# Scatter of the partial last token tile through spare rows, and earlier placement of the next-to-last routing batch

A Trainium2 kernel in raw Bass, reviewed for correctness before it was run.

## The reference

~~~python
import numpy as np
import jax
import jax.numpy as jnp
def _softmax(x, axis=-1):
    return jax.nn.softmax(x, axis=axis)
def _gelu(x):
    return jax.nn.gelu(x, approximate=True)
def _silu(x):
    return jax.nn.silu(x)
def _sigmoid(x):
    return jax.nn.sigmoid(x)
def _layernorm(x, axis=-1, eps=1e-05):
    m = jnp.mean(x, axis=axis, keepdims=True)
    v = jnp.var(x, axis=axis, keepdims=True)
    return (x - m) / jnp.sqrt(v + eps)
def _scatter_add(tgt, idx, src, axis=0):
    return tgt.at[idx].add(src)
def _segment_sum(src, seg, n):
    return jax.ops.segment_sum(src, seg, n)
kernel_name = 'mk_gnn_ffn_d1_gnn_r32_8581ef'
def setup_inputs(seed: int=0):
    np.random.seed(seed)
    _w = jnp.asarray
    def _rec_inputs():
        import jax
        import jax.numpy as jnp
        _gk = jax.random.key(seed)
        x = -0.0003713 + 1 * jax.random.normal(jax.random.fold_in(_gk, 1), (3125, 256), jnp.float32)
        src = jax.random.randint(jax.random.fold_in(_gk, 2), (50000,), 0, 3125, jnp.int32)
        dst = jax.random.randint(jax.random.fold_in(_gk, 3), (50000,), 0, 3125, jnp.int32)
        _o = jnp.argsort(dst, stable=True)
        src = src[_o]
        dst = dst[_o]
        return (x, src, dst)
    x, src, dst = _rec_inputs()
    def _L0_gnn_setup():
        import jax, jax.numpy as jnp
        import numpy as np
        N = 50000
        E = 12500
        D_IN = 256
        D_HID = 256
        D_OUT = 256
        def _sage_conv(x, edge_index, W_l, W_r, b):
            src, dst = (edge_index[0], edge_index[1])
            msgs = x[src]
            agg_sum = jax.ops.segment_sum(msgs, dst, num_segments=x.shape[0])
            deg = jax.ops.segment_sum(jnp.ones((edge_index.shape[1],), x.dtype), dst, num_segments=x.shape[0])
            agg = agg_sum / jnp.maximum(deg, 1.0)[:, None]
            return agg @ W_l + x @ W_r + b
        key = jax.random.key(seed)
        ks = jax.random.split(key, 8)
        x = jax.random.normal(ks[0], (N, D_IN), dtype=jnp.float32)
        edge_index = jax.random.randint(ks[1], (2, E), 0, N, dtype=jnp.int64)
        def glorot(k, fan_in, fan_out):
            lim = float(np.sqrt(6.0 / (fan_in + fan_out)))
            return jax.random.uniform(k, (fan_in, fan_out), jnp.float32, -lim, lim)
        return {'x': x, 'edge_index': edge_index, 'W1_l': glorot(ks[2], D_IN, D_HID), 'W1_r': glorot(ks[3], D_IN, D_HID), 'b1': jnp.zeros((D_HID,), jnp.float32), 'W2_l': glorot(ks[4], D_HID, D_OUT), 'W2_r': glorot(ks[5], D_HID, D_OUT), 'b2': jnp.zeros((D_OUT,), jnp.float32)}
    _L0_gnn_all = _L0_gnn_setup()
    _L0_gnn_in = {k: v for k, v in _L0_gnn_all.items() if k in ('W1_l', 'W1_r', 'b1', 'W2_l', 'W2_r', 'b2')}
    del _L0_gnn_all
    def _L0_ffn_setup():
        import jax, jax.numpy as jnp
        import numpy as np
        NUM_EXPERTS = 8
        TOP_K = 2
        B, S, D = (8, 256, 256)
        def _moe(tokens, router_w, w1, b1, w2, b2):
            N = tokens.shape[0]
            E = router_w.shape[0]
            logits = tokens.astype(jnp.float32) @ router_w.astype(jnp.float32).T
            probs = jax.nn.softmax(logits, axis=-1)
            rw, re = jax.lax.top_k(probs, TOP_K)
            if TOP_K > 1:
                rw = rw / jnp.maximum(rw.sum(-1, keepdims=True), 1e-12)
            rw = rw.astype(tokens.dtype)
            combine = jnp.zeros((N, E), tokens.dtype).at[jnp.arange(N)[:, None], re].set(rw)
            out = tokens
            for e in range(E):
                h = jax.nn.gelu(tokens @ w1[e] + b1[e], approximate=False)
                y = h @ w2[e] + b2[e]
                out = out + combine[:, e:e + 1] * y
            return out
        key = jax.random.key(seed)
        ks = jax.random.split(key, 4)
        scale = 1.0 / np.sqrt(D).astype(np.float32)
        return {'input_embeddings': jax.random.normal(ks[0], (B, S, D), jnp.float32), 'router_w': jax.random.normal(ks[1], (NUM_EXPERTS, D), jnp.float32) * scale, 'w1': jax.random.normal(ks[2], (NUM_EXPERTS, D, D), jnp.float32) * scale, 'b1': jnp.zeros((NUM_EXPERTS, D), jnp.float32), 'w2': jax.random.normal(ks[3], (NUM_EXPERTS, D, D), jnp.float32) * scale, 'b2': jnp.zeros((NUM_EXPERTS, D), jnp.float32)}
    _L0_ffn_all = _L0_ffn_setup()
    _L0_ffn_in = {k: v for k, v in _L0_ffn_all.items() if k in ('router_w', 'w1', 'b1', 'w2', 'b2')}
    del _L0_ffn_all
    return {'x': x, 'src': src, 'dst': dst, 'L0_gnn_W1_l': _L0_gnn_in['W1_l'], 'L0_gnn_W1_r': _L0_gnn_in['W1_r'], 'L0_gnn_b1': _L0_gnn_in['b1'], 'L0_gnn_W2_l': _L0_gnn_in['W2_l'], 'L0_gnn_W2_r': _L0_gnn_in['W2_r'], 'L0_gnn_b2': _L0_gnn_in['b2'], 'L0_ffn_router_w': _L0_ffn_in['router_w'], 'L0_ffn_w1': _L0_ffn_in['w1'], 'L0_ffn_b1': _L0_ffn_in['b1'], 'L0_ffn_w2': _L0_ffn_in['w2'], 'L0_ffn_b2': _L0_ffn_in['b2']}
def reference(x, src, dst, L0_gnn_W1_l, L0_gnn_W1_r, L0_gnn_b1, L0_gnn_W2_l, L0_gnn_W2_r, L0_gnn_b2, L0_ffn_router_w, L0_ffn_w1, L0_ffn_b1, L0_ffn_w2, L0_ffn_b2):
    import jax
    import jax.numpy as jnp
    def _L0_gnn_ref(x, edge_index, W1_l, W1_r, b1, W2_l, W2_r, b2):
        import jax, jax.numpy as jnp
        import numpy as np
        N = 50000
        E = 12500
        D_IN = 256
        D_HID = 256
        D_OUT = 256
        def _sage_conv(x, edge_index, W_l, W_r, b):
            src, dst = (edge_index[0], edge_index[1])
            msgs = x[src]
            agg_sum = jax.ops.segment_sum(msgs, dst, num_segments=x.shape[0])
            deg = jax.ops.segment_sum(jnp.ones((edge_index.shape[1],), x.dtype), dst, num_segments=x.shape[0])
            agg = agg_sum / jnp.maximum(deg, 1.0)[:, None]
            return agg @ W_l + x @ W_r + b
        h = _sage_conv(x, edge_index, W1_l, W1_r, b1)
        h = jax.nn.relu(h)
        out = _sage_conv(h, edge_index, W2_l, W2_r, b2)
        return out
    def _L0_ffn_ref(input_embeddings, router_w, w1, b1, w2, b2):
        import jax, jax.numpy as jnp
        import numpy as np
        NUM_EXPERTS = 8
        TOP_K = 2
        B, S, D = (8, 256, 256)
        def _moe(tokens, router_w, w1, b1, w2, b2):
            N = tokens.shape[0]
            E = router_w.shape[0]
            logits = tokens.astype(jnp.float32) @ router_w.astype(jnp.float32).T
            probs = jax.nn.softmax(logits, axis=-1)
            rw, re = jax.lax.top_k(probs, TOP_K)
            if TOP_K > 1:
                rw = rw / jnp.maximum(rw.sum(-1, keepdims=True), 1e-12)
            rw = rw.astype(tokens.dtype)
            combine = jnp.zeros((N, E), tokens.dtype).at[jnp.arange(N)[:, None], re].set(rw)
            out = tokens
            for e in range(E):
                h = jax.nn.gelu(tokens @ w1[e] + b1[e], approximate=False)
                y = h @ w2[e] + b2[e]
                out = out + combine[:, e:e + 1] * y
            return out
        b, s, d = input_embeddings.shape
        tokens = input_embeddings.reshape(b * s, d)
        return _moe(tokens, router_w, w1, b1, w2, b2).reshape(b, s, d)
    edge_index = jnp.stack([src, dst])
    x = x + _L0_gnn_ref(_layernorm(x, axis=-1), edge_index, L0_gnn_W1_l, L0_gnn_W1_r, L0_gnn_b1, L0_gnn_W2_l, L0_gnn_W2_r, L0_gnn_b2)
    x = x + _L0_ffn_ref(_layernorm(x, axis=-1)[None], L0_ffn_router_w, L0_ffn_w1, L0_ffn_b1, L0_ffn_w2, L0_ffn_b2)[0]
    return x
_drawn_inputs = setup_inputs
def setup_inputs(seed=0):
    import zlib
    import numpy as np
    out = dict(_drawn_inputs(seed))
    spreads = {'L0_gnn_b1': (0.0, 0.1),
     'L0_gnn_b2': (0.0, 0.1),
     'L0_ffn_b1': (0.0, 0.378),
     'L0_ffn_b2': (0.0, 0.1)}
    factors = {}
    for name, (base, spread) in spreads.items():
        noise = np.random.default_rng([zlib.crc32(name.encode()), seed]).standard_normal(out[name].shape)
        drawn = base * np.exp(spread * noise) if base else spread * noise
        out[name] = jnp.asarray(drawn.astype(out[name].dtype))
    for name, factor in factors.items():
        out[name] = (out[name] * factor).astype(out[name].dtype)
    return out
~~~

## The kernel before

This version passed the check below.

Parts that the change does not touch are left out, as marked.

~~~python
from contextlib import ExitStack
import concourse.bass as bass
from concourse import mybir
F32 = mybir.dt.float32
F16 = mybir.dt.float16
I32 = mybir.dt.int32
U32 = mybir.dt.uint32
ALU = mybir.AluOpType
ACT = mybir.ActivationFunctionType
AX = mybir.AxisListType
RMAX = bass.bass_isa.ReduceOp.max
P = 128
EPS = 1e-5
EXPONENT_AT = 23
def build(nc, x, src, dst, w1l, w1r, b1, w2l, w2r, b2, router_w, ew1, eb1, ew2, eb2, out):
    N, D = x.shape
    E = src.shape[0]
    KD = D // P
    NT = -(-N // P)
    LAST = N - (NT - 1) * P
    WD = 5
    KEYS = NT * WD
    GW = 8
    HALF = 2
    OF_BANK = 4
    NW = NT * P // WD
    NGROUP = NW // GW
    WPP = P
    NG = NW // WPP
    PARTS = ((0, 3), (3, NG))
    NEED = [-(-(t + 1) * P // (GW * WD)) for t in range(NT)]
    LEAD = 2
    FIRST_GROUPS = NEED[LEAD - 1]
    X_PARTS = ((0, 2), (2, 6), (6, 12), (12, 18), (18, NT - 1), (NT - 1, NT))
    LN_PARTS = ((0, 2), (2, 6), (6, 12), (12, 18), (18, NT))
    DEG_AT = 400
    RUN = 125
    FIRSTS = 4
    CHUNK = FIRSTS * RUN
    NCH = E // CHUNK
    ALL_COLS = 400
    ALL_ROWS = E // ALL_COLS
    AC = NT * P + GW * WD
    SPARE_AT = NT * P
    NE = router_w.shape[0]
    TOPK = 2
    BATCH = 4
    FIRST_OF = (0, 4, 8, 12, 16, 20, 23)
    NB = len(FIRST_OF)
    IN_BATCH = [b - a for a, b in zip(FIRST_OF, FIRST_OF[1:] + (NT,))]
    KEPT = 2 * BATCH
    LAST_AT = (NB - 1) * BATCH + IN_BATCH[-1] - 1
    SUMS = 4
    PAIR = 2 * P
    REGION = N + PAIR + (-(N + PAIR)) % 16
    MAX_PAIRS = (TOPK * N) // PAIR + NE
    UNITS = 4
    MIN_ROUNDS = -(-TOPK * N // (PAIR * UNITS))
    MAX_ROUNDS = -(-MAX_PAIRS // UNITS)
    NTAB = UNITS * MAX_ROUNDS + 4
    MID_BATCH = 3
    XW = D + 8
    COEF, CHOSEN, NODE_ID = D, D + TOPK, D + 2 * TOPK
    FILL_ROWS = 2048
    XS_ROWS = -(-(NE * REGION + PAIR) // (FILL_ROWS // 2)) * (FILL_ROWS // 2)
    FILLS = -(-XS_ROWS // FILL_ROWS)
    assert FILLS < NT - 4
    assert NCH <= P and NCH * CHUNK == E and ALL_ROWS <= P and ALL_ROWS * ALL_COLS == E
    assert max(IN_BATCH) <= BATCH and FIRST_OF[-1] + BATCH <= NB * BATCH
    assert NW == NG * WPP and NW * WD == NT * P and NGROUP * GW == NW and NEED[-1] == NGROUP and KEYS <= P and GW == 2 * OF_BANK and OF_BANK % HALF == 0 and OF_BANK * P == 512
    with ExitStack() as ctx:
        def sb(name, shape, dt):
            return ctx.enter_context(nc.sbuf_tensor(name, shape, dt))
        def sem(name):
            return ctx.enter_context(nc.semaphore(name))
        bank = [ctx.enter_context(nc.psum_tensor(f"bank{i}", [P, 512], F32)) for i in range(4, 8)]
        counts_ps = ctx.enter_context(nc.psum_tensor("counts_ps", [P, 4, 512], F32))
        z1_dram = nc.dram_tensor("z1_dram", (NT * P, D), F32, kind="Internal").ap()
        z2_dram = nc.dram_tensor("z2_dram", (NT * P, D), F32, kind="Internal").ap()
        y2_dram = nc.dram_tensor("y2_dram", (NT * P, 2 * D), F16, kind="Internal").ap()
        xs_dram = nc.dram_tensor("xs_dram", (XS_ROWS, XW), F32, kind="Internal").ap()
        pad_dram = nc.dram_tensor("pad_dram", (FILL_ROWS // 16, XW), F32, kind="Internal").ap()
        adj = sb("adj", [P, NT, AC], F16)
# ... lines 84 to 94 left out
        lo_t = sb("lo_t", [P, 2 * ALL_COLS], F16)
        rows = sb("rows", [P, 4 * D], F32)
        xt, nrm, nrm_t, zi = (rows[:, k * D:(k + 1) * D] for k in range(4))
        zt = sb("zt", [P, D], F32)
        yo = sb("yo", [P, 2 * D], F16)
# ... lines 100 to 107 left out
        flag_i = sb("flag_i", [P, 2], I32)
        edge_i = rows[0:ALL_ROWS, 0:ALL_COLS].bitcast(I32)
        edge_lo = rows[0:ALL_ROWS, 2 * D:2 * D + ALL_COLS]
        edge_dst = key_t[0:ALL_ROWS, :].bitcast(F32)
        edge_blk = lo_t[0:ALL_ROWS, :].bitcast(F32)
# ... lines 113 to 117 left out
        STEP = 4
        STEPS = ALL_COLS // STEP
# ... lines 120 to 172 left out
        oh_used = [0]
        def later(shape, dt, flat=onehots, used=oh_used):
            n = 1
            for d in shape:
# ... lines 177 to 184 left out
        def later_h(shape):
            n = shape[0] if len(shape) == 1 else shape[0] * shape[1]
            a = onehots[:, oh_used[0]:oh_used[0] + n]
            oh_used[0] += n + n % 2
            return a if len(shape) == 1 else a.rearrange("p (a b) -> p a b", b=shape[1])
        tok = ([w_flat[:, k * XW:(k + 1) * XW] for k in range(2 * KD - 1)] + [lo_t[:, 0:2 * XW].bitcast(F32)]
               + [later([XW], F32) for _ in range(KEPT - 2 * KD)])
        meta = key_t[:, 2 * NTAB:2 * NTAB + 2 * NB * BATCH * (XW - D)].bitcast(F32).rearrange("p (t c) -> p t c", c=XW - D)
        uo = yo[:, :].bitcast(F32)
        tri = later_h([P])
        ones_h = later_h([P])
        rw_t = later([KD, NE], F32)
        iota_e = later([NE], F32)
        iota_ei = later([NE], I32)
        lg = later([BATCH, NE], F32)
        mx = later([BATCH, NE], F32)
        mix = later([BATCH, NE], U32)
        less = later([BATCH, NE], F32)
        ex = later([BATCH, NE], F32)
        pick = later([BATCH, TOPK], F32)
        mask = later([BATCH * TOPK, NE], F32)
        both = later_h([BATCH, NE])
        pairs_of = later_h([BATCH, NE])
        before = later_h([BATCH + 1, NE])
        esum = later([BATCH], F32)
        resum = later([BATCH], F32)
        prob = later([BATCH, TOPK], F32)
        base_e = later([NE], F32)
        pos = later([BATCH, NE], F32)
        posm = later([BATCH * TOPK, NE], F32)
        slot_f = later([BATCH * TOPK], F32)
        slots = later([NB * BATCH * TOPK], U32)
        node = later([NB * BATCH], F32)
        mid_f = later([2, NE], F32)
        mid_i = later([2, NE], I32)
        mid = later([2, NE], F32)
        b1_t = later([KD, NE], F32)
        assert oh_used[0] <= 2 * GW * (P + KEYS)
        FREE_TILES = 2 * KD * D // P
        ew2_sb, eb2_sb = (adj[:, n * NE:(n + 1) * NE, 0:2 * KD * D].bitcast(F32) for n in range(2))
        assert 2 * NE <= NT and KD == 2
        def ew(of, e, k):
            return of[:, bass.ds(e, 1), k * D:(k + 1) * D].rearrange("p a n -> p (a n)")
        moe_used = [2 * KD * D]
        def expert(shape, dt):
            n = 2
            for d in shape:
                n *= d
            if moe_used[0] % AC == 0:
                moe_used[0] += 2 * KD * D
            if moe_used[0] // AC != (moe_used[0] + n - 1) // AC:
                moe_used[0] = (moe_used[0] // AC + 1) * AC + 2 * KD * D
            assert moe_used[0] % AC + n <= AC
            return later(shape, dt, adj_flat, moe_used)
        def halves(a):
            return a.rearrange("p (h n) -> p h n", h=2)
        xe = [halves(expert([2 * XW], F32)) for _ in range(2)]
        w1_of = [expert([KD, D], F32) for _ in range(2)]
        xe_t = [expert([KD * PAIR], F32) for _ in range(2)]
        ge_t = [expert([KD * PAIR], F32) for _ in range(2)]
        ysum = [halves(expert([2 * D], F32)) for _ in range(2)]
        ye = [halves(expert([2 * D], F32)) for _ in range(UNITS)]
# ... lines 247 to 249 left out
        ids = [expert([2], U32) for _ in range(UNITS)]
        match = [[expert([TOPK], F32) for _ in range(2)] for _ in range(2)]
        tab_c = expert([2 * NTAB], F32)
        tab_id = expert([2 * NTAB], F32)
# ... lines 254 to 282 left out
        S = {n: sem(n) for n in names}
# ... lines 284 to 287 left out
        DIRECT = 2
        CHUNKS = ((0, 5), (5, 10), (10, 15), (15, 20), (20, NT - DIRECT))
        NQ = len(CHUNKS)
# ... lines 291 to 311 left out
        rel_at = (counts_ps[0:RUN, 2, 0:sizes[0]], counts_ps[0:RUN, 2, 0:sizes[1]])
        def tile_rows(ap, t):
            return ap[bass.ds(t * P, P), :]
        def all_z1(engine):
# ... lines 316 to 320 left out
        def _(sp):
# ... lines 322 to 338 left out
            sp.wait_ge(S["pad_ok"], 1)
            sp.dma_start(yx[0:LAST, NT - 1, :], x[(NT - 1) * P:N, :]).then_inc(x1_in[-1], 16)
            for t in range(NT):
                sp.wait_ge(S["z1_in"], t + 1)
# ... lines 343 to 392 left out
            sp.dma_start(zi[:, :], z2_dram[(NT - 1) * P:, :]).then_inc(S["z_in"], 16)
            sp.dma_start(xt[0:LAST, :], x[(NT - 1) * P:N, :]).then_inc(S["x_in"], 16)
            sp.wait_ge(S["u_ready"], NT - 1)
            sp.dma_start(out[(NT - 2) * P:(NT - 1) * P, :], uo).then_inc(S["u_out"], 16)
            sp.wait_ge(S["u_ready"], NT)
            sp.dma_start(out[(NT - 1) * P:, :], uo[0:LAST, :]).then_inc(S["u_out"], 16)
            sp.wait_ge(S["table"], 1)
            rounds = sp.value_load(nround_i[0:1, 0:1], min_val=MIN_ROUNDS, max_val=MAX_ROUNDS)
# ... lines 401 to 414 left out
            for q in range(2):
                sp.wait_ge(scattered[q], 16 * TOPK * len(range(q, NT, 2)))
            load_rows(first_row, 0)
            load_rows(row_of(1), 1)
# ... lines 419 to 438 left out
        def _(pool):
            g = nc.gpsimd
            g.iota(wstart, [[WD, NW]], base=0, channel_multiplier=0).then_inc(S["iota"], 1)
            g.iota(wlo_i, [[WD * WPP, NG]], base=-1, channel_multiplier=WD).then_inc(S["iota"], 1)
            g.iota(iota_4[:, :, :], [[1, P], [0, HALF]], base=1, channel_multiplier=0,
                   allow_small_or_imprecise_dtypes=True).then_inc(S["iota"], 1)
            pool.wait_ge(S["consts"], 1)
            g.affine_select(out=ident[:, :], in_=ident[:, :], compare_op=ALU.not_equal, fill=1.0, base=0,
                            pattern=[[-1, P]], channel_multiplier=1).then_inc(S["iota"], 1)
            def root_of(c):
                at = slice(*LN_PARTS[c])
                pool.wait_ge(S["var1_in"], c + 1)
                g.tensor_tensor(ln_scale[:, at], veps[:, at], minus_half[:, at], ALU.pow).then_inc(S["pool_step"], 1)
                pool.wait_ge(S["pool_step"], c + 1)
                g.tensor_tensor(ln_bias[:, at], ln_scale[:, at], nmean[:, at], ALU.mult).then_inc(S["rstd1_in"], 1)
            def run_gathers(part):
                pool.wait_ge(S["start_ix"], part + 1)
                for k in range(*PARTS[part]):
                    for r, v in ((run_d, runs_dst), (run_s, runs_src)):
                        g.indirect_dma_start(r[:, k, :], None, v,
                                             bass.IndirectOffsetOnAxis(ap=start_u[:, k:k + 1], axis=1)
                                             ).then_inc(run_in[part], 16)
            root_of(0)
            root_of(1)
            pool.wait_ge(S["chunk_ix"], 1)
            for part, (lo, hi) in enumerate(PARTS):
                for k in range(lo, hi):
                    g.indirect_dma_start(crow[:, k, :], None, runs_of_dst,
                                         bass.IndirectOffsetOnAxis(ap=row_u[:, k:k + 1], axis=0)
                                         ).then_inc(chunk_in[part], 16)
            root_of(2)
            run_gathers(0)
            root_of(3)
            run_gathers(1)
            root_of(4)
            pool.wait_ge(S["flag_in"], len(PARTS))
            g.partition_all_reduce(flag_all[:, :], flag[:, :], P, RMAX).then_inc(S["flag_all"], 1)
            pool.wait_ge(S["counted"], NGROUP)
            g.iota(iota_ei, [[1, NE]], base=0, channel_multiplier=0).then_inc(S["iota"], 1)
            g.iota(iota_j, [[1, NTAB]], base=0, channel_multiplier=0).then_inc(S["iota"], 1)
            pool.wait_ge(S["tri_in"], 1)
            g.affine_select(out=node[:, LAST_AT:LAST_AT + 1], in_=node[:, LAST_AT:LAST_AT + 1], compare_op=ALU.is_ge, fill=0.0,
                            base=LAST - 1, pattern=[[0, 1]], channel_multiplier=-1).then_inc(S["iota"], 1)
            g.iota(meta[:, :, NODE_ID - D:NODE_ID - D + 1], [[P, NB * BATCH], [0, 1]], base=0, channel_multiplier=1,
                   allow_small_or_imprecise_dtypes=True).then_inc(S["iota"], 1)
            g.affine_select(out=tri, in_=tri, compare_op=ALU.is_gt, fill=0.0, base=0,
                            pattern=[[1, P]], channel_multiplier=-1).then_inc(S["iota"], 1)
            def root(t):
                pool.wait_ge(S["var_in"], t + 1)
                g.tensor_tensor(stat[:, 8:9], stat[:, 9:10], stat[:, 10:11], ALU.pow).then_inc(S["rstd_in"], 1)
            def scatter(t, j, rows=P):
                pool.wait_ge(S["slots"], j + 1)
                pool.sem_inc(S["pool_held"], 1)
                for k in range(TOPK):
                    g.indirect_dma_start(xs_dram, bass.IndirectOffsetOnAxis(
                        ap=slots[0:rows, t * TOPK + k:t * TOPK + k + 1], axis=0),
                        tok[t % KEPT][0:rows, :], None).then_inc(scattered[t % 2], 16)
                if t > 0:
                    pool.wait_ge(scattered[(t - 1) % 2], ((t - 1) // 2 + 1) * (16 * TOPK))
                    pool.sem_inc(S["tok_free"], 1)
            pool.wait_ge(S["filled"], 16 * FILLS)
            for u in range(UNITS):
                for h in range(2):
                    at = NE * REGION + (2 * u + h) * (PAIR // 8)
                    pool.dma_start(xs_dram[at:at + PAIR // 8, :], pad_dram[0:PAIR // 8, :]).then_inc(ye_out[u], 16)
            pool.sem_inc(S["tok_free"], KEPT)
            to_scatter = [(t0 + q, j) for j, t0 in enumerate(FIRST_OF) for q in range(IN_BATCH[j])]
            for t in range(NT):
                root(t)
                if t >= BATCH + 1:
                    scatter(*to_scatter[t - BATCH - 1])
            for t, j in to_scatter[NT - BATCH - 1:]:
                scatter(t, j, LAST if t == NT - 1 else P)
            pool.wait_ge(S["table"], 1)
            pool.wait_ge(S["u_out"], 16 * NT)
            rounds = pool.value_load(nround_i[0:1, 0:1], min_val=MIN_ROUNDS, max_val=MAX_ROUNDS)
            with pool.Fori(0, rounds) as n:
                for u in range(UNITS):
                    i = n * UNITS + u
                    before_it = pool.value_load(tab_wi[0:1, bass.ds(i, 1)], min_val=0, max_val=MAX_PAIRS)
                    for q in range(UNITS):
                        pool.wait_ge(ye_out[q], (before_it + (UNITS - 1 - q)) // UNITS * 32 + 32)
                    for h in range(2):
                        pool.wait_ge(S["ye_in"], n * (2 * UNITS) + (2 * u + h + 5))
                        pool.sem_inc(S["pool_held"], 1)
                        g.indirect_dma_start(out, bass.IndirectOffsetOnAxis(ap=ids[u][:, h:h + 1], axis=0), ye[u][:, h, :],
                                             None, bounds_check=N - 1, oob_is_err=False, compute_op=ALU.add
                                             ).then_inc(ye_out[u], 16)
        def group_onehots(dve, group, slot):
            if group >= 2:
                dve.wait_ge(S["counted"], group - 1)
# ... lines 530 to 538 left out
        def group_counts(pe, group, slot):
            pe.wait_ge(S["onehot"], group + 1)
            for g in range(GW // HALF):
                stat_g = oh_src[0:RUN, slot, g * HALF * P:(g + 1) * HALF * P].rearrange("p (k w) -> p k w", w=HALF)
                mov_g = oh_key[0:RUN, slot, g * HALF * KEYS:(g + 1) * HALF * KEYS].rearrange("p (k w) -> p k w", w=HALF)
                for h in range(HALF):
                    bank_of, at = divmod(g * HALF + h, OF_BANK)
                    last = nc.tensor.matmul(counts_ps[:, 2 * slot + bank_of, at * P:at * P + KEYS],
                                            stat_g[:, :, h:h + 1].rearrange("p k a -> p (k a)"),
                                            mov_g[:, :, h:h + 1].rearrange("p k a -> p (k a)"), start=True, stop=True)
            last.then_inc(S["counted"], 1)
        def group_keep(act, group, at):
            act.wait_ge(S["counted"], group + 1)
            nc.scalar.activation(
                adj[:, :, bass.ds(at, GW * WD)].rearrange("p b (h d) -> p b h d", d=WD),
                counts_ps[:, 2 * (group % 2):2 * (group % 2) + 2, :].rearrange("p g (w c) -> p (g w) c", w=OF_BANK)
                [:, :, 0:KEYS].rearrange("p h (b d) -> p b h d", d=WD),
                ACT.Copy).then_inc(S["adj_in"], 1)
        @block.vector
        def _(dve):
            v = nc.vector
            count = [0]
            base = [0]
            def link(ins):
                count[0] += 1
                ins.then_inc(chain, 1)
                dve.wait_ge(chain, base[0] + count[0])
            v.memset(ident[:, :], 0.0).then_inc(S["consts"], 1)
            v.memset(one_h[:, :], 1.0)
# ... lines 568 to 651 left out
            link(v.tensor_copy(dchunk_f, dchunk))
            dve.wait_ge(S["iota"], 3)
            for j in range(FIRSTS):
                last = v.tensor_scalar(below[:, j, :], wstart, dchunk_f[:, j * RUN:j * RUN + 1], None, ALU.is_gt)
# ... lines 656 to 734 left out
            with dve.If(dve.value_load(flag_i[0:1, 0:1], min_val=0, max_val=1) == 1):
                n = [0]
                def then(ins, at=0):
                    n[0] += 1
                    ins.then_inc(S["all_keys"], 1)
                    dve.wait_ge(S["all_keys"], at + n[0])
                dve.wait_ge(S["projected"], NT)
                all_z1(dve)
# ... lines 743 to 790 left out
            def phase2_split(t):
                if t == 0:
                    all_z1(dve)
                else:
                    dve.wait_ge(S["y2_out"], 32 * t)
                split_y(t + NT, (yo[:, 0:D], yo[:, D:2 * D]), s2, b2b[:, :])
# ... lines 797 to 804 left out
                    phase2_split(t - 2)
                for group in groups[1:]:
                    group_onehots(dve, group, group % 2)
                root_rows(t)
            hidden_rows(NT - 1)
            dve.wait_ge(S["y2_out"], 32 * (NT - DIRECT))
            for t, root_to in zip(range(NT - DIRECT, NT), (zt[:, :], uo)):
                split_y(t + NT, yrow(t), s2, b2b[:, :], root_to)
            dve.wait_ge(S["counted"], NGROUP)
            dve.wait_ge(S["projected"], 2 * NT)
            link(v.memset(node, 0.0))
            for j, n in enumerate(IN_BATCH):
                last = v.memset(node[:, j * BATCH:j * BATCH + n], 1.0)
            link(last)
            v.memset(before[:, 0:1, :], 0.0)
            v.memset(ones_h, 1.0)
            v.memset(meta, 0.0)
            v.memset(tri, 1.0).then_inc(S["tri_in"], 1)
            dve.wait_ge(S["iota"], 9)
            link(v.tensor_copy(iota_e, iota_ei))
            link(v.tensor_scalar(base_e, iota_e, float(REGION), None, ALU.mult))
            link(v.tensor_scalar(rdeg[:, :], rdeg[:, :], i2, None, ALU.mult))
            dve.sem_inc(S["sums_free"], 1)
            def x2_and_norm(t):
                s, k, alone = (t + 2) % SUMS, t % KEPT, t == 0
                dve.wait_ge(S["z_in"], 16 * (t + 1 + NT))
                dve.wait_ge(S["x_in"], 16 * (t + 1))
                if alone:
                    dve.wait_ge(S["z2_last"], 16 * DIRECT)
                else:
                    dve.wait_ge(S["u_ready"], t)
                v.tensor_tensor(zt[:, :], zi[:, :], xt[:, :], ALU.add).then_inc(S["zx_taken"], 1)
                dve.wait_ge(S["zx_taken"], t + 1)
                dve.wait_ge(S["agg"], t + 1 + NT)
                d = rdeg[:, bass.ds(t, 1)]
                link(v.scalar_tensor_tensor(zt[:, :], counts_ps[:, s, 0:D], d, zt[:, :], ALU.mult, ALU.add))
                v.scalar_tensor_tensor(zt[:, :], counts_ps[:, s, D:2 * D], d, zt[:, :], ALU.mult, ALU.add
# ... lines 842 to 848 left out
                dve.wait_ge(S["rstd_in"], t + 1)
                v.tensor_scalar(tok[k][:, 0:D], zt[:, :], stat[:, 6:7], stat[:, 8:9], ALU.subtract, ALU.mult
                                ).then_inc(S["normed"], 1)
                dve.wait_ge(S["normed"], t + 1 + NT)
                if not alone:
                    dve.wait_ge(S["u_out"], t * 16)
                v.tensor_tensor(uo, zt[:, :], tok[k][:, 0:D], ALU.add).then_inc(S["u_ready"], 1)
            def each(a, n):
                return a.rearrange("p (t a) -> p t a", a=1).to_broadcast((P, a.shape[1], n))
            def choose(j):
                dve.wait_ge(S["logits"], FIRST_OF[j] + IN_BATCH[j])
                v.tensor_copy(lg, bank[1][:, 0:BATCH * NE].rearrange("p (t e) -> p t e", e=NE)
                              ).then_inc(S["logits_in"], 1)
# ... lines 862 to 870 left out
                link(last)
                link(v.tensor_copy(pick, mix[:, :, 0:TOPK]))
                v.tensor_copy(meta[:, FIRST_OF[j]:FIRST_OF[j] + BATCH, CHOSEN - D:NODE_ID - D], pick)
                link(v.tensor_tensor(mask, iota_e.rearrange("p (a e) -> p a e", a=1).to_broadcast((P, BATCH * TOPK, NE)),
                                     each(pick.rearrange("p t k -> p (t k)"), NE), ALU.is_equal))
                by_rank = mask.rearrange("p (t k) e -> p t k e", k=TOPK)
                link(v.tensor_tensor(both, by_rank[:, :, 0, :], by_rank[:, :, 1, :], ALU.add))
                link(v.tensor_tensor(both, both, each(node[:, j * BATCH:(j + 1) * BATCH], NE), ALU.mult))
                v.tensor_copy(pairs_of[:, 0:1, :], both[:, 0:1, :])
                link(v.tensor_tensor(pairs_of[:, 1:, :], both[:, 1:, :], both[:, 0:BATCH - 1, :], ALU.add))
# ... lines 881 to 885 left out
                link(v.reciprocal(resum, esum))
                link(v.tensor_tensor(prob, ex[:, :, 0:TOPK], each(resum, TOPK), ALU.mult))
                link(v.tensor_reduce(esum, prob, AX.X, ALU.add))
                link(v.tensor_scalar(esum, esum, 1e-12, None, ALU.max))
                link(v.reciprocal(resum, esum))
                v.tensor_tensor(meta[:, FIRST_OF[j]:FIRST_OF[j] + BATCH, COEF - D:CHOSEN - D], prob, each(resum, TOPK), ALU.mult)
            def place(j):
                dve.wait_ge(S["prefix"], j + 1)
                link(v.tensor_tensor(pos, bank[3][:, 0:BATCH * NE].rearrange("p (t e) -> p t e", e=NE),
                                     base_e.rearrange("p (a e) -> p a e", a=1).to_broadcast((P, BATCH, NE)), ALU.add))
                v.tensor_tensor(base_e, base_e, bank[3][:, BATCH * NE:(BATCH + 1) * NE], ALU.add)
                for k in range(TOPK):
                    last = v.tensor_tensor(posm.rearrange("p (t k) e -> p t k e", k=TOPK)[:, :, k, :],
                                           mask.rearrange("p (t k) e -> p t k e", k=TOPK)[:, :, k, :], pos, ALU.mult)
                link(last)
                for q in range(IN_BATCH[j]):
                    t = FIRST_OF[j] + q
                    v.tensor_copy(tok[t % KEPT][:, D:XW], meta[:, t:t + 1, :].rearrange("p t c -> p (t c)"))
                link(v.tensor_reduce(slot_f, posm, AX.X, ALU.add))
                v.tensor_copy(slots[:, FIRST_OF[j] * TOPK:(FIRST_OF[j] + BATCH) * TOPK], slot_f).then_inc(S["slots"], 1)
            for t in range(NT):
                x2_and_norm(t)
                j = t // BATCH
                if t % BATCH == 0 and 0 < j < NB - 1:
                    choose(j - 1)
                if t % BATCH == 1 and 0 < j < NB - 1:
                    place(j - 1)
                    if j == MID_BATCH:
                        link(v.scalar_tensor_tensor(mid_f[:, 0, :], iota_e, -float(REGION), base_e, ALU.mult, ALU.add))
                        v.tensor_copy(mid_i[:, 0, :], mid_f[:, 0, :])
                        link(v.tensor_scalar(mid_i[:, 1, :], mid_f[:, 0, :], float(PAIR - 1), None, ALU.add))
                        link(v.tensor_scalar(mid_i, mid_i, PAIR.bit_length() - 1, None, ALU.logical_shift_right))
                        v.tensor_copy(mid, mid_i)
                if t == FIRST_OF[NB - 1]:
                    choose(NB - 2)
            place(NB - 2)
            choose(NB - 1)
            place(NB - 1)
            dve.wait_ge(S["agg"], 2 * NT)
            link(v.scalar_tensor_tensor(cnt, iota_e, -float(REGION), base_e, ALU.mult, ALU.add))
            link(v.tensor_scalar(nt_i, cnt, float(PAIR - 1), None, ALU.add))
            link(v.tensor_scalar(nt_i, nt_i, PAIR.bit_length() - 1, None, ALU.logical_shift_right))
            v.tensor_copy(jf, iota_j)
            link(v.tensor_copy(cum[0], nt_i))
            for n, d in enumerate((1, 2, 4)):
                v.tensor_copy(cum[n + 1][:, 0:d], cum[n][:, 0:d])
                link(v.tensor_tensor(cum[n + 1][:, d:NE], cum[n][:, d:NE], cum[n][:, 0:NE - d], ALU.add))
            total = cum[3][:, NE - 1:NE]
            v.tensor_copy(bound[:, 0:NE], cum[3])
            v.tensor_copy(bound[:, 2 * NE - 1:], total)
            v.tensor_tensor(bound[:, NE:2 * NE - 1], cum[3][:, 0:NE - 1], mid[:, 0, 1:NE], ALU.add)
            v.tensor_copy(weight[:, 0:NE], mid[:, 1, :])
            v.tensor_tensor(weight[:, NE:], cum[0], mid[:, 1, :], ALU.subtract)
            v.tensor_scalar(skip, cum[0], -1.0, REGION / PAIR, ALU.mult, ALU.add)
            link(v.tensor_scalar(nround_i[:, 1:2], total, float(UNITS - 1), None, ALU.add))
            def over(a, n):
                return a.rearrange("p (e a) -> p e a", a=1).to_broadcast((P, n, NTAB))
            link(v.tensor_tensor(past, jf.rearrange("p (a j) -> p a j", a=1).to_broadcast((P, 2 * NE, NTAB)),
                                 over(bound, 2 * NE), ALU.is_ge))
            v.tensor_reduce(tab_e, past[:, 0:NE, :].rearrange("p e j -> p j e"), AX.X, ALU.add)
            link(v.tensor_tensor(skipped, past[:, 0:NE, :], over(skip, NE), ALU.mult))
# ... lines 947 to 950 left out
            link(v.tensor_tensor(tab_row, tab_row, jf, ALU.add))
            v.tensor_scalar(tab_ri, tab_row, float(PAIR), float(NE * REGION), ALU.mult, ALU.min)
            v.tensor_copy(tab_ei, tab_ef)
            v.tensor_copy(tab_wi, tab_w)
# ... lines 955 to 985 left out
        def _(pe):
# ... lines 987 to 1033 left out
            def counts(group):
# ... lines 1035 to 1038 left out
                group_counts(pe, group, group % 2)
            pe.wait_ge(S["iota"], 4)
            turn(0)
            pe.wait_ge(S["wsq"], 1)
# ... lines 1043 to 1070 left out
            def project(t):
# ... lines 1072 to 1076 left out
                last.then_inc(S["projected"], 1)
            def aggregate(t, to, between={}, ready=None, freed=()):
                for b in range(NT):
                    if ready is not None:
# ... lines 1081 to 1110 left out
            with pe.If(pe.value_load(flag_i[0:1, 0:1], min_val=0, max_val=1) == 1):
                pe.wait_ge(S["adj_in"], FIRST_GROUPS)
                pe.sem_inc(S["all_counted"], 2)
                with pe.Fori(0, NW) as wi:
# ... lines 1115 to 1117 left out
                    with pe.Fori(0, STEPS // 2) as i:
                        for q in range(2):
# ... lines 1120 to 1123 left out
                            last.then_inc(S["all_counted"], 1)
                    te.matmul(counts_ps[:, 0, 0:KEYS], zero_h, all_iota[:, 0:KEYS], start=False, stop=True
                              ).then_inc(S["all_window"], 1)
                pe.wait_ge(S["all_kept"], NW + 1)
# ... lines 1128 to 1143 left out
            def turn_token(t):
                pe.wait_ge(S["normed"], t + 1 + NT)
                pe.wait_ge(S["nrm_t_in"], t + 2 * NT)
                for c in range(KD):
                    last = te.transpose(bank[0][:, c * P:(c + 1) * P], tok[t % KEPT][:, c * P:(c + 1) * P], ident[:, :])
                last.then_inc(S["nrm_tr"], 1)
            def score(t):
                j = max(n for n in range(NB) if FIRST_OF[n] <= t)
                q = t - FIRST_OF[j]
                pe.wait_ge(S["nrm_t_in"], t + 1 + 2 * NT)
# ... lines 1154 to 1157 left out
                                     start=(c == 0), stop=(c == KD - 1))
                last.then_inc(S["logits"], 1)
            def prefix(j):
                pe.wait_ge(S["masks"], j + 1)
                te.matmul(bank[3][:, 0:BATCH * NE], tri, both.rearrange("p t e -> p (t e)"), start=True, stop=False)
                te.matmul(bank[3][:, 0:BATCH * NE], ones_h, before[:, 0:BATCH, :].rearrange("p t e -> p (t e)"),
                          start=False, stop=True)
                te.matmul(bank[3][:, BATCH * NE:(BATCH + 1) * NE], ones_h,
                          before[:, BATCH:, :].rearrange("p t e -> p (t e)"), start=True, stop=True
                          ).then_inc(S["prefix"], 1)
            def first_reads(b):
                for c, (lo, _) in enumerate(CHUNKS):
                    if b == lo:
                        pe.wait_ge(y2_in[c], 16)
                if b >= NT - DIRECT:
                    pe.wait_ge(S["yz_in"], b + 1 + NT)
            aggregate(0, counts_ps[:, 2, :], {4: [turn_last_hidden], 9: [lambda: project(2 * NT - 1)]}, first_reads)
            pe.wait_ge(S["rw_in"], 16 * KD)
            pe.wait_ge(S["iota"], 9)
            for t in range(1, NT):
                if t > 1:
                    pe.wait_ge(S["sums_free"], max(1, t - SUMS + 2))
                between = {}
                if t >= 2:
                    between[3] = [lambda: turn_token(t - 2)]
                    between[10] = [lambda: score(t - 2)]
                if t % BATCH == 1 and t // BATCH > 0 and t < FIRST_OF[NB - 1]:
                    between[NT - 1] = [lambda: prefix(t // BATCH - 1)]
                if t == NT - 1:
                    between[16] = [lambda: turn_token(t - 1)]
                    between[NT - 3] = [lambda: score(t - 1)]
                aggregate(t, counts_ps[:, (t + 2) % SUMS, :], between)
            prefix(NB - 2)
            turn_token(NT - 1)
            score(NT - 1)
            prefix(NB - 1)
            def turn_rows(s, arrived):
                pe.wait_ge(xe_in[s], arrived)
                for h in range(2):
                    for k in range(KD):
                        last = te.transpose(xt_ps[s][:, k * PAIR + h * P:k * PAIR + (h + 1) * P],
                                            xe[s][:, h, k * P:(k + 1) * P], ident[:, :])
                last.then_inc(S["xe_tr"], 1)
            def hidden(i, s, arrived):
                pe.wait_ge(w1_in[s], arrived)
                pe.wait_ge(S["xe_t_in"], i + 1)
                for m in range(KD):
                    for k in range(KD):
                        last = te.matmul(hid_ps[s][:, m * PAIR:(m + 1) * PAIR], w1_of[s][:, k, m * P:(m + 1) * P],
                                         xe_t[s][:, k * PAIR:(k + 1) * PAIR], start=(k == 0), stop=(k == KD - 1))
                last.then_inc(S["hid"], 1)
            def result(i, s):
# ... lines 1210 to 1212 left out
                for h in range(2):
                    for m in range(KD):
                        last = te.matmul(y_ps[s][:, h, :], ge_t[s][:, m * PAIR + h * P:m * PAIR + (h + 1) * P],
                                         ew(ew2_sb, e, m), start=(m == 0), stop=(m == KD - 1))
                last.then_inc(S["ye_ps"], 1)
# ... lines 1218 to 1233 left out
        def _(act):
# ... lines 1235 to 1348 left out
            for t in range(NT - DIRECT, NT):
# ... lines 1350 to 1352 left out
                act.wait_ge(S["yz_in"], t + 1 + NT)
                act.dma_start(z2_dram[t * P:(t + 1) * P, :], zt[:, :] if t < NT - 1 else uo).then_inc(S["z2_last"], 16)
            act.wait_ge(S["y2_out"], 32 * (NT - DIRECT))
            act.wait_ge(S["h_in"], NT)
# ... lines 1357 to 1401 left out
_INS = ["x", "src", "dst", "L0_gnn_W1_l", "L0_gnn_W1_r", "L0_gnn_b1", "L0_gnn_W2_l", "L0_gnn_W2_r", "L0_gnn_b2",
        "L0_ffn_router_w", "L0_ffn_w1", "L0_ffn_b1", "L0_ffn_w2", "L0_ffn_b2"]
def kernel(**inputs):
# ... lines 1405 to 1410 left out
    for name in _INS:
        a = _np.ascontiguousarray(inputs[name])
        arrays[f"in_{name}"] = a
        args.append(nc.dram_tensor(f"in_{name}", a.shape, _mybir.dt.from_np(a.dtype), kind="ExternalInput").ap())
    out = nc.dram_tensor("out_0", arrays["in_x"].shape, F32, kind="ExternalOutput").ap()
# ... lines 1416 to 1420 left out
~~~

## The change

The partial last tile used to be scattered with only its 53 valid rows. It now scatters all 128 rows, and its padding rows go to distinct spare rows at the end of `xs_dram` that no expert reads. The addresses come from a small `spare` table that Pool builds and Vector adds to the masked slots. The prefix, placement and first scatter of the next-to-last batch also move ahead of the last tile's normalisation, to shorten the tail before the experts start.

~~~diff
--- before.py
+++ after.py
@@ -61,9 +61,9 @@
     MID_BATCH = 3
     XW = D + 8
     COEF, CHOSEN, NODE_ID = D, D + TOPK, D + 2 * TOPK
     FILL_ROWS = 2048
-    XS_ROWS = -(-(NE * REGION + PAIR) // (FILL_ROWS // 2)) * (FILL_ROWS // 2)
+    XS_ROWS = -(-(NE * REGION + PAIR + TOPK * P) // (FILL_ROWS // 2)) * (FILL_ROWS // 2)
     FILLS = -(-XS_ROWS // FILL_ROWS)
     assert FILLS < NT - 4
     assert NCH <= P and NCH * CHUNK == E and ALL_ROWS <= P and ALL_ROWS * ALL_COLS == E
     assert max(IN_BATCH) <= BATCH and FIRST_OF[-1] + BATCH <= NB * BATCH
@@ -214,8 +214,9 @@
         posm = later([BATCH * TOPK, NE], F32)
         slot_f = later([BATCH * TOPK], F32)
         slots = later([NB * BATCH * TOPK], U32)
         node = later([NB * BATCH], F32)
+        spare = later([TOPK], F32)
         mid_f = later([2, NE], F32)
         mid_i = later([2, NE], I32)
         mid = later([2, NE], F32)
         b1_t = later([KD, NE], F32)
@@ -478,22 +479,26 @@
             g.iota(iota_j, [[1, NTAB]], base=0, channel_multiplier=0).then_inc(S["iota"], 1)
             pool.wait_ge(S["tri_in"], 1)
             g.affine_select(out=node[:, LAST_AT:LAST_AT + 1], in_=node[:, LAST_AT:LAST_AT + 1], compare_op=ALU.is_ge, fill=0.0,
                             base=LAST - 1, pattern=[[0, 1]], channel_multiplier=-1).then_inc(S["iota"], 1)
+            g.iota(spare, [[P, TOPK]], base=NE * REGION + PAIR, channel_multiplier=1,
+                   allow_small_or_imprecise_dtypes=True).then_inc(S["iota"], 1)
+            g.affine_select(out=spare, in_=spare, compare_op=ALU.is_ge, fill=0.0, base=-LAST,
+                            pattern=[[0, TOPK]], channel_multiplier=1).then_inc(S["iota"], 1)
             g.iota(meta[:, :, NODE_ID - D:NODE_ID - D + 1], [[P, NB * BATCH], [0, 1]], base=0, channel_multiplier=1,
                    allow_small_or_imprecise_dtypes=True).then_inc(S["iota"], 1)
             g.affine_select(out=tri, in_=tri, compare_op=ALU.is_gt, fill=0.0, base=0,
                             pattern=[[1, P]], channel_multiplier=-1).then_inc(S["iota"], 1)
             def root(t):
                 pool.wait_ge(S["var_in"], t + 1)
                 g.tensor_tensor(stat[:, 8:9], stat[:, 9:10], stat[:, 10:11], ALU.pow).then_inc(S["rstd_in"], 1)
-            def scatter(t, j, rows=P):
+            def scatter(t, j):
                 pool.wait_ge(S["slots"], j + 1)
                 pool.sem_inc(S["pool_held"], 1)
                 for k in range(TOPK):
                     g.indirect_dma_start(xs_dram, bass.IndirectOffsetOnAxis(
-                        ap=slots[0:rows, t * TOPK + k:t * TOPK + k + 1], axis=0),
-                        tok[t % KEPT][0:rows, :], None).then_inc(scattered[t % 2], 16)
+                        ap=slots[:, t * TOPK + k:t * TOPK + k + 1], axis=0),
+                        tok[t % KEPT], None).then_inc(scattered[t % 2], 16)
                 if t > 0:
                     pool.wait_ge(scattered[(t - 1) % 2], ((t - 1) // 2 + 1) * (16 * TOPK))
                     pool.sem_inc(S["tok_free"], 1)
             pool.wait_ge(S["filled"], 16 * FILLS)
@@ -503,13 +508,16 @@
                     pool.dma_start(xs_dram[at:at + PAIR // 8, :], pad_dram[0:PAIR // 8, :]).then_inc(ye_out[u], 16)
             pool.sem_inc(S["tok_free"], KEPT)
             to_scatter = [(t0 + q, j) for j, t0 in enumerate(FIRST_OF) for q in range(IN_BATCH[j])]
             for t in range(NT):
+                if t == NT - 1:
+                    scatter(*to_scatter[t - BATCH - 1])
+                    scatter(*to_scatter[t - BATCH])
                 root(t)
-                if t >= BATCH + 1:
+                if BATCH + 1 <= t < NT - 1:
                     scatter(*to_scatter[t - BATCH - 1])
-            for t, j in to_scatter[NT - BATCH - 1:]:
-                scatter(t, j, LAST if t == NT - 1 else P)
+            for t, j in to_scatter[NT - BATCH:]:
+                scatter(t, j)
             pool.wait_ge(S["table"], 1)
             pool.wait_ge(S["u_out"], 16 * NT)
             rounds = pool.value_load(nround_i[0:1, 0:1], min_val=MIN_ROUNDS, max_val=MAX_ROUNDS)
             with pool.Fori(0, rounds) as n:
@@ -819,9 +827,9 @@
             v.memset(before[:, 0:1, :], 0.0)
             v.memset(ones_h, 1.0)
             v.memset(meta, 0.0)
             v.memset(tri, 1.0).then_inc(S["tri_in"], 1)
-            dve.wait_ge(S["iota"], 9)
+            dve.wait_ge(S["iota"], 11)
             link(v.tensor_copy(iota_e, iota_ei))
             link(v.tensor_scalar(base_e, iota_e, float(REGION), None, ALU.mult))
             link(v.tensor_scalar(rdeg[:, :], rdeg[:, :], i2, None, ALU.mult))
             dve.sem_inc(S["sums_free"], 1)
@@ -901,10 +909,16 @@
                 for q in range(IN_BATCH[j]):
                     t = FIRST_OF[j] + q
                     v.tensor_copy(tok[t % KEPT][:, D:XW], meta[:, t:t + 1, :].rearrange("p t c -> p (t c)"))
                 link(v.tensor_reduce(slot_f, posm, AX.X, ALU.add))
+                if j == NB - 1:
+                    at = (IN_BATCH[j] - 1) * TOPK
+                    link(v.scalar_tensor_tensor(slot_f[:, at:at + TOPK], slot_f[:, at:at + TOPK], node[:, LAST_AT:LAST_AT + 1],
+                                                spare, ALU.mult, ALU.add))
                 v.tensor_copy(slots[:, FIRST_OF[j] * TOPK:(FIRST_OF[j] + BATCH) * TOPK], slot_f).then_inc(S["slots"], 1)
             for t in range(NT):
+                if t == NT - 1:
+                    place(NB - 2)
                 x2_and_norm(t)
                 j = t // BATCH
                 if t % BATCH == 0 and 0 < j < NB - 1:
                     choose(j - 1)
@@ -917,9 +931,8 @@
                         link(v.tensor_scalar(mid_i, mid_i, PAIR.bit_length() - 1, None, ALU.logical_shift_right))
                         v.tensor_copy(mid, mid_i)
                 if t == FIRST_OF[NB - 1]:
                     choose(NB - 2)
-            place(NB - 2)
             choose(NB - 1)
             place(NB - 1)
             dve.wait_ge(S["agg"], 2 * NT)
             link(v.scalar_tensor_tensor(cnt, iota_e, -float(REGION), base_e, ALU.mult, ALU.add))
@@ -1172,9 +1185,9 @@
                 if b >= NT - DIRECT:
                     pe.wait_ge(S["yz_in"], b + 1 + NT)
             aggregate(0, counts_ps[:, 2, :], {4: [turn_last_hidden], 9: [lambda: project(2 * NT - 1)]}, first_reads)
             pe.wait_ge(S["rw_in"], 16 * KD)
-            pe.wait_ge(S["iota"], 9)
+            pe.wait_ge(S["iota"], 11)
             for t in range(1, NT):
                 if t > 1:
                     pe.wait_ge(S["sums_free"], max(1, t - SUMS + 2))
                 between = {}
@@ -1185,10 +1198,10 @@
                     between[NT - 1] = [lambda: prefix(t // BATCH - 1)]
                 if t == NT - 1:
                     between[16] = [lambda: turn_token(t - 1)]
                     between[NT - 3] = [lambda: score(t - 1)]
+                    between[NT - 1] = [lambda: prefix(NB - 2)]
                 aggregate(t, counts_ps[:, (t + 2) % SUMS, :], between)
-            prefix(NB - 2)
             turn_token(NT - 1)
             score(NT - 1)
             prefix(NB - 1)
             def turn_rows(s, arrived):
~~~

## The check

The check is the build for the chip, then a run in the instruction-level simulator with its race detector on. The run must end, and the outputs must be finite and agree with the reference within bounds. The ways it can end:

A. it passes
B. a data race: two accesses to the same memory (SBUF, PSUM or DRAM) that nothing orders, a PSUM bank conflict among them
C. a semaphore race: a wait that different increments can meet, or an increment or clear that is not ordered with a wait and can change what the wait sees
D. deadlock or hang: instructions wait on each other for ever, whether the build finds the cycle, the simulator stops, or the run times out
E. NaN or inf turns up in an output or on the way
F. wrong values: finite, but they differ from the reference by more than the check allows
G. a read of memory that was never written or still holds another tile's data, or an access out of bounds
H. the build refuses the kernel: no space, an operand or instruction that the hardware rules do not allow, or a check of the builder such as low-precision accumulation
I. the chip stops the program with an error

## The review, before the run

**Sizes.** N=3125 gives NT=25, LAST=53, REGION=3392 and NE*REGION=27136. Pad rows occupy 27136..27391. `spare` holds 27392 + 128k + p, at most 27647. XS_ROWS is 27648 both before and after, so FILLS stays 14 and every index is in bounds. Expert reads start at most at NE*REGION and span 256 rows, so no spare row is read. The padding rows' addresses are distinct for each p and k.

**Mask.** `node[:, LAST_AT]` (column 25) is 1 for p<=52. `spare` is kept where p-53>=0. Therefore `slot_f*node+spare` keeps valid slots and redirects the others. The slice at=2..3 is tile 24's. All values are exact in fp32. The tensor_reduce before it and the new op are both linked.

**SBUF room.** `spare` adds 4 fp16 units to the `later` area. The total is about 3556 of 4048, so the assert holds.

**Padding rows of tok.** All 128 rows are computed, and `xt` rows past 53 hold the previous tile's finite x. `tok` is written on all 128 rows, columns 0:D by the normalisation and D:XW by the copy of `meta`, so the wider scatter reads nothing unwritten.

**`iota` counts.** Four early increments, then iota_ei, iota_j, node, spare twice, meta and tri make 11. Both late waits shown were raised from 9 to 11.

**Order around t=24, looking for a cycle:**
- PE runs score(22) at b=10, turn_token(23) at 16, score(23) at 22 and prefix(5) at 24 of aggregate(24).
- Prefix(5) needs choose(5). That needs 23 logits, and DVE runs it after x2_and_norm(23).
- DVE place(5) needs only prefix(5), and it precedes x2_and_norm(24).
- Pool scatter(20) needs `slots`>=6 from place(5), and then root(24) follows.
- Aggregate(24) needs `sums_free`>=22, which tile 20 has already given.

No edge points back. Scatters 0..18, then 19 and 20, then 21..24 cover each tile once, so the `scattered` totals are unchanged.

**Reuse.** Prefix(6) overwrites bank[3] after `masks`>=7, which follows place(5) in DVE order. `both`, `before` and `mask` are rewritten by choose(6), also after place(5). Place(5) writes tok slots 4, 5 and 6, already freed for tiles 20..22. It also writes slots columns 40..47, while place(6) rewrites 46..53. Scatters 20..22 read 40..45, so nothing in flight is hit.

**Least trusted place: building `spare` on Pool.** `g.iota(spare, ...)` writes the tile. The very next Pool instruction, `g.affine_select(out=spare, in_=spare, ...)`, reads and rewrites it. The first increments `iota`, but Pool never waits for that increment. The consumer's wait for 11 orders DVE after both instructions, but it does not order the second after the first.

The other in-place selects (`ident`, `node`, `tri`) read DVE data behind `consts` or `tri_in`. An older Pool-to-Pool dependency, `ln_scale` into `ln_bias` in `root_of`, goes over identical partitions. It still has `pool.wait_ge(S["pool_step"], c + 1)` between the two instructions. DVE likewise links its read-after-write pairs. The new pair breaks that discipline, and a detector that does not take program order as completion would report it. The missing line is a Pool wait for `iota`>=8.

The counter-argument comes from the Trainium skill's page "GPSIMD Engine Reference". It says a Q7 core begins the next instruction after its own share of the previous one, and it warns specifically about partitions written by another core. Here each core rereads its own 16 partitions. If the detector models that, the pair is ordered and the version passes. The `pool_step` wait suggests that it is stricter.

Chances: A 0.36, B 0.54, C 0.02, D 0.03, E 0.01, F 0.02, G 0.01, H 0.01, I 0.00.

Forecast: B.

## The result

The version failed with a data race.

~~~text
RaceCondition: Single-core race (core 0)
READ(onehots) without proper synchronization with prior op WRITE(onehots) which is Pool instruction #41, but this READ is only synchronized with Pool instructions through #36.
Prior Instruction I-686 :  PL Iota out=[dt.float32@onehots_set+1712:[[2024, 128], [1, 2]]] pattern=[[128, 2]] base=27392 channel_multiplier=1  update:S[iota]++1
Current Instruction I-687 :  PL TensorScalarAffineSelect out=[dt.float32@onehots_set+1712:[[2024, 128], [1, 2]]] in=[R[Pool_zero], dt.float32@onehots_set+1712:[[2024, 128], [1, 2]]] base=-53 pattern=[[0, 2]] channel_multiplier=1 compare_op=AluOpType.is_ge fill_value=nan  update:S[iota]++1
~~~

## The repair

A later version passed the same check. Against the failing version:

~~~diff
--- before.py
+++ after.py
@@ -476,18 +476,19 @@
             g.partition_all_reduce(flag_all[:, :], flag[:, :], P, RMAX).then_inc(S["flag_all"], 1)
             pool.wait_ge(S["counted"], NGROUP)
             g.iota(iota_ei, [[1, NE]], base=0, channel_multiplier=0).then_inc(S["iota"], 1)
             g.iota(iota_j, [[1, NTAB]], base=0, channel_multiplier=0).then_inc(S["iota"], 1)
             pool.wait_ge(S["tri_in"], 1)
             g.affine_select(out=node[:, LAST_AT:LAST_AT + 1], in_=node[:, LAST_AT:LAST_AT + 1], compare_op=ALU.is_ge, fill=0.0,
                             base=LAST - 1, pattern=[[0, 1]], channel_multiplier=-1).then_inc(S["iota"], 1)
             g.iota(spare, [[P, TOPK]], base=NE * REGION + PAIR, channel_multiplier=1,
                    allow_small_or_imprecise_dtypes=True).then_inc(S["iota"], 1)
+            pool.wait_ge(S["iota"], 8)
             g.affine_select(out=spare, in_=spare, compare_op=ALU.is_ge, fill=0.0, base=-LAST,
                             pattern=[[0, TOPK]], channel_multiplier=1).then_inc(S["iota"], 1)
             g.iota(meta[:, :, NODE_ID - D:NODE_ID - D + 1], [[P, NB * BATCH], [0, 1]], base=0, channel_multiplier=1,
                    allow_small_or_imprecise_dtypes=True).then_inc(S["iota"], 1)
             g.affine_select(out=tri, in_=tri, compare_op=ALU.is_gt, fill=0.0, base=0,
                             pattern=[[1, P]], channel_multiplier=-1).then_inc(S["iota"], 1)
             def root(t):
                 pool.wait_ge(S["var_in"], t + 1)
                 g.tensor_tensor(stat[:, 8:9], stat[:, 9:10], stat[:, 10:11], ALU.pow).then_inc(S["rstd_in"], 1)
~~~

## Why

**The fault.** The change adds two neighbouring Pool instructions on one buffer. `g.iota(spare, [[P, TOPK]], base=NE * REGION + PAIR, ...)` writes the two columns of `spare` on all 128 partitions. `g.affine_select(out=spare, in_=spare, ..., base=-LAST, ...)` then reads those same columns and writes them back. Each carries `.then_inc(S["iota"], 1)`, but no wait stands between them.

The tool names this pair. The prior instruction is an Iota with `base=27392`, and NE * REGION + PAIR = 8 * 3392 + 256 = 27392. The current one is an affine select with `base=-53`, and LAST = 53. Both use `onehots_set+1712` with the pattern `[[2024, 128], [1, 2]]`, so the read covers exactly the bytes just written. For this pair, being on the same engine, one after the other, was not enough for the detector. It wants the read to follow the completion of Pool instruction #41, while the waits Pool has passed reach only #36.

The wait before the pair does not help. `pool.wait_ge(S["tri_in"], 1)` orders Pool after Vector's memsets, and its value was given before `spare` was written. The raised waits, `dve.wait_ge(S["iota"], 11)` and `pe.wait_ge(S["iota"], 11)`, order Vector and the tensor engine after both instructions. They say nothing about the order between the two.

The neighbouring code does not have this fault. The in-place selects on `node` and `tri` read what Vector wrote, behind `tri_in`, and the one on `ident` is behind `consts`. `root_of` has one Pool instruction feeding the next, and there `pool.wait_ge(S["pool_step"], c + 1)` stands between the two.

**The repair.** Its single line is `pool.wait_ge(S["iota"], 8)` between the pair. The increments in Pool's code order are `wstart`, `wlo_i`, `iota_4`, `ident` (4), `iota_ei` (5), `iota_j` (6), the `node` select (7) and the `spare` iota (8). The select, `meta` and `tri` make 9, 10 and 11 and are issued after the wait. Among the lines shown, the value 8 can therefore be reached only once the write has completed. The earlier version's wait for 9 agrees with this count before the two new increments.

This is a cure and not a silencing: the read now cannot start before the write is done. The totals stay at 11, so no other wait had to move.

**What had no part.** Everything else in the change is the same in the passing version. That covers the full-height scatter, the spare rows in `XS_ROWS`, the masked add in `place`, the earlier `place(NB - 2)` and `prefix(NB - 2)`, and the new order of `scatter` and `root`. The pass of the repaired version clears these lines under this check.

**Not settled.** The message does not say which printed line is #36. It shows `fill_value=nan` and an operand `R[Pool_zero]` where the code says `fill=0.0`. It does not explain this, and the repaired version passes with the same `fill`. What values the failing version would have produced is not run.

## On a chip

No harm on a chip is shown. The Trainium skill's "GPSIMD Engine Reference" reports stale reads, measured on trn2, where a Pool instruction reads partitions that a different core wrote just before; here both instructions cover the same 128 partitions, so each core rereads its own sixteen. The page does not state that a core's own writes have landed before its next instruction reads them, so only the checker's objection is certain.

## The review in hindsight

The review forecast B and named the exact pair. The deciding step was to ask what orders the second Pool instruction after the first, instead of stopping at the consumers: "The first increments `iota`, but Pool never waits for that increment." It saw that the consumer's wait for 11 orders Vector after both instructions, but not the second after the first.

It then compared the pair with the same engine's older code. It found that every other in-place select reads Vector's data, and that `root_of` puts a `pool_step` wait between a Pool write and a Pool read on identical partitions. That gave a reason, before any run, to expect a detector that does not take program order as completion. The missing line it proposed, a Pool wait for `iota`>=8, is the line that the repair adds.

It left 0.36 on a pass, because the skill page warns only about other cores' partitions. This was a fair doubt: that page describes the chip and does not settle what the detector demands. No real flaw shows. Its closed suspicions (bounds, mask, the order around tile 24, slot reuse) agree with the pass of the repaired version.

## What to carry to other kernels

When a change adds an instruction that works in place on a buffer, find who wrote that buffer last. If it was the same engine, look for a wait or an explicit drain that covers that write's completion, since for this pair neither program order nor an increment that only other engines waited for satisfied the race detector. Raising the consumers' wait values after adding increments is a separate duty and does not order the producers among themselves. An older pair on the same engine that carries a wait, as in `root_of`, is a good model to hold the new code against.
